# A change to a kernel

A Trainium2 kernel in raw Bass. Each change is traced through the code before it is run; then its result is given, and at the end why.

## The inputs

The reference program's inputs, by name, type and shape:

~~~text
x: float32 [4, 1024, 256]
ctx_1024: float32 [4, 64, 256]
mask_BxSxS2_ik1: int32 [4, 1024, 64]
L0_xattn_w_q: float32 [256, 256]
L0_xattn_b_q: float32 [256]
L0_xattn_w_k: float32 [256, 256]
L0_xattn_b_k: float32 [256]
L0_xattn_w_v: float32 [256, 256]
L0_xattn_b_v: float32 [256]
L0_xattn_w_o: float32 [256, 256]
L0_xattn_b_o: float32 [256]
L0_xattn_ln_gamma: float32 [256]
L0_xattn_ln_beta: float32 [256]
~~~

## The kernel

This version passes the check below. Lines that stand in the diff are not repeated here, as marked.

~~~python
from contextlib import ExitStack
import numpy as np
import concourse.bass as bass
from concourse import mybir
F32 = mybir.dt.float32
F32R = mybir.dt.float32r
I32 = mybir.dt.int32
ALU = mybir.AluOpType
ACT = mybir.ActivationFunctionType
AX_X = mybir.AxisListType.X
P = 128
BATCHES, QUERIES, KEYS, D = 4, 1024, 64, 256
HEADS = 16
DK = D // HEADS
CHUNK = 512
TILES = CHUNK // P
PER_BATCH = QUERIES // CHUNK
CHUNKS = BATCHES * PER_BATCH
PAIRS = HEADS // 2
PC = D // P
QB = 8
QN = CHUNK // QB
SCALE = float(DK) ** -0.5
BIG = 2.0 ** 100
# ... lines 25 to 31 stand in the diff
        def sb(name, shape, dt=F32):
            return ctx.enter_context(nc.sbuf_tensor(name, shape, dt))
        def bank(name, n=1):
            return ctx.enter_context(nc.psum_tensor(name, [P, n, 512], F32))
        def sem(name):
            return ctx.enter_context(nc.semaphore(name))
        con = sb("con", [P, CONSTS])
        bcol = sb("bcol", [P, 4])
        brow = sb("brow", [P, 4, D])
        ctx_t = sb("ctx_t", [P, PC, BATCHES, 2, KEYS])
        wq_sb = sb("wq_sb", [P, PC, D])
        wk_sb = sb("wk_sb", [P, PC, D])
        wv_sb = sb("wv_sb", [P, PC, D])
        wo_sb = sb("wo_sb", [P, PC, D])
        wq_h = sb("wq_h", [P, PC, D], F32R)
        wq_l = sb("wq_l", [P, PC, D], F32R)
        kt = sb("kt", [P, 2, BATCHES, KEYS])
        k_h = sb("k_h", [P, 2, BATCHES, KEYS], F32R)
        k_l = sb("k_l", [P, 2, BATCHES, KEYS], F32R)
        keys_mask = sb("keys_mask", [P, 2, 2, 2, 256], F32R)
        keys_low = sb("keys_low", [P, 2, 2, 2, 256], F32R)
        keys_max = sb("keys_max", [P, 2, 2, 2, 256], F32R)
        v_bd = sb("v_bd", [P, BATCHES, PAIRS, 32])
        xt_sb = sb("xt_sb", [P, 2, PC, CHUNK])
        xt_h = sb("xt_h", [P, 2, PC, CHUNK], F32R)
        xt_l = sb("xt_l", [P, 2, PC, CHUNK], F32R)
        m_sb = sb("m_sb", [KEYS, 2, CHUNK], I32)
        q_high = sb("q_high", [P, NQ, 2, 2, CHUNK], F32R)
        q_low = sb("q_low", [P, NQ, 2, 2, CHUNK], F32R)
        nmax = sb("nmax", [P, 2, TILES, HEADS])
        probs = sb("probs", [P, NP_, CHUNK])
        cx = sb("cx", [P, 2, 2, CHUNK])
        den_sb = sb("den_sb", [P, 2, CHUNK])
        den_t = sb("den_t", [P, 2, QN])
        rec_t = sb("rec_t", [P, 2, QN])
        rec = sb("rec", [P, 2, 2, CHUNK])
        cn = sb("cn", [P, 2, 2, CHUNK])
        x_sb = sb("x_sb", [P, 3, TILES, D])
        xb = sb("xb", [P, 3, TILES, D])
        res = sb("res", [P, 2, TILES, D])
        stat = sb("stat", [P, 2, TILES, 6])
        mv = sb("mv", [P, 2, TILES, 2])
        veps = sb("veps", [P, 2, TILES])
        rstd = sb("rstd", [P, 2, TILES])
        nmean = sb("nmean", [P, 2, TILES])
        shift = sb("shift", [P, 2, TILES])
        half_neg = sb("half_neg", [P, TILES])
        y = sb("y", [P, 2, TILES, D])
        rec_dram = nc.dram_tensor("rec_dram", (2, P, QN), F32, kind="Internal").ap()
        ps_max = bank("ps_max", 2)
        ps_s = bank("ps_s", 2)
        ps_c = bank("ps_c")
        ps_d = bank("ps_d")
        ps_q = bank("ps_q")
        ps_o = bank("ps_o")
        in_con, in_ctx, in_wk, in_wq, in_wv, in_wo, in_rows = (sem(n) for n in (
            "in_con", "in_ctx", "in_wk", "in_wq", "in_wv", "in_wo", "in_rows"))
        in_xt = [sem(f"in_xt{i}") for i in range(2)]
        in_mask = [sem(f"in_mask{i}") for i in range(2)]
        in_x = [sem(f"in_x{i}") for i in range(3)]
        k_done, v_done = sem("k_done"), sem("v_done")
        q_done, max_done, turn_done = sem("q_done"), sem("max_done"), sem("turn_done")
        s_done, pv_done, o_done = sem("s_done"), sem("pv_done"), sem("o_done")
# ... lines 95 to 107 stand in the diff
        stored = [sem(f"stored{i}") for i in range(2)]
        def region(p):
# ... lines 110 to 115 stand in the diff
        def _(sp):
            def load_xt(c):
                if c >= 2:
                    sp.wait_ge(xl_done, c - 1)
                    sp.wait_ge(xh_done, c - 1)
                sp.dma_start(xt_sb[:, c % 2], xT[c]).then_inc(in_xt[c % 2], 16)
            def load_mask(c):
                if c >= 2:
                    sp.wait_ge(mask_done, 2 * (c - 1))
                sp.dma_start(m_sb[:, c % 2], maskT[c]).then_inc(in_mask[c % 2], 16)
            def load_x(c):
                if c >= 3:
                    sp.wait_ge(xb_done, c - 2)
                sp.dma_start(x_sb[:, c % 3], x[c]).then_inc(in_x[c % 3], 16)
            def spread_denominators(c):
                sp.wait_ge(den_done, c + 1)
                if c >= 2:
                    sp.wait_ge(rec_done, c - 1)
                for quad in range(4):
                    sp.dma_start(den_t[32 * quad:32 * quad + 32, c % 2],
                                 den_sb[32 * quad:32 * quad + 4, c % 2].rearrange("r (b n) -> r b n", b=QB)
                                 ).then_inc(den_in[c % 2], 16)
            def broadcast_reciprocals(c):
                sp.wait_ge(rec_done, c + 1)
                if c >= 2:
                    sp.wait_ge(cn_done, 2 * (c - 1))
                sp.dma_start(rec_dram[c % 2], rec_t[:, c % 2]).then_inc(rec_out[c % 2], 16)
                sp.wait_ge(rec_out[c % 2], 16 * (c // 2 + 1))
                for j in range(2):
                    sp.dma_start(rec[:, c % 2, j],
                                 rec_dram[c % 2].rearrange("(g j b) n -> g j (b n)", j=2, b=QB)[:, j]
                                 .unsqueeze(1).to_broadcast([8, DK, CHUNK])).then_inc(rec_in[c % 2], 16)
# ... lines 148 to 167 stand in the diff
                if step + 1 < CHUNKS:
                    load_x(step + 1)
                if 0 <= step - 2 < CHUNKS:
                    spread_denominators(step - 2)
                if 0 <= step - 2 < CHUNKS:
                    broadcast_reciprocals(step - 2)
                if 0 <= step - 4 < CHUNKS:
                    store(step - 4)
            store(CHUNKS - 1)
            for c in (CHUNKS - 2, CHUNKS - 1):
                sp.wait_ge(stored[c % 2], 16 * (c // 2 + 1))
        @block.tensor
        def _(pe):
            def project_keys():
                pe.wait_ge(in_ctx, 16)
                pe.wait_ge(in_wk, 16)
                for j in range(2):
                    for d in range(PC):
                        mm = pe.matmul(ps_max[:, j, 0:256], wk_sb[:, d, j * P:(j + 1) * P],
                                       ctx_t[:, d, :, 0, :], start=d == 0, stop=d == PC - 1)
                mm.then_inc(k_done, 1)
            def project_values():
# ... lines 190 to 196 stand in the diff
                pe.wait_ge(xh_done, c + 1)
                pe.wait_ge(xl_done, c + 1)
                n = 2 * c + j
# ... lines 200 to 229 stand in the diff
            def turn_max(c):
                pe.wait_ge(nm_done, TILES * (c + 1))
                if c >= 3:
                    pe.wait_ge(res_done, 2 * (c - 2))
                if c == 0:
                    pe.wait_ge(in_con, 32)
                for t in range(TILES):
                    mm = pe.transpose(ps_o[0:HEADS, 0, t * P:(t + 1) * P], nmax[:, c % 2, t],
                                      con[:, IDENT:IDENT + P])
                mm.then_inc(turn_done, 1)
            def scores(c, p):
# ... lines 241 to 252 stand in the diff
                          start=True, stop=False)
                pe.matmul(ps_s[:, k % 2], keys_low[:, s, half, j, lo:hi], q_high[:, c % NQ, half, j],
                          start=False, stop=False)
                if p == 0:
                    pe.wait_ge(neg_done, 2 * (c + 1))
                pe.matmul(ps_s[:, k % 2], keys_max[:, s, half, j, lo:hi], q_low[:, c % NQ, half, j],
                          start=False, stop=True).then_inc(s_done, 1)
            def values(k):
                c, p = divmod(k, PAIRS)
# ... lines 262 to 267 stand in the diff
                          start=True, stop=True)
                if p == 0 and c >= 1:
                    pe.wait_ge(den_done, c)
                pe.matmul(ps_d[32 * quad:32 * quad + 32, 0], con[:, ONES + 32 * j:ONES + 32 * j + 32],
                          probs[:, k % NP_], start=j == 0, stop=j == 1,
                          skip_group_check=True).then_inc(pv_done, 1)
            def output(c, i):
                if c == 0 and i == 0:
                    pe.wait_ge(in_wo, 16)
                pe.wait_ge(cn_done, 2 * (c + 1))
                if i == 0:
                    pe.wait_ge(res_done, 2 * c) if c else None
                    pe.wait_ge(neg_done, 2 * min(c + 3, CHUNKS))
                else:
                    pe.wait_ge(res_done, 2 * c + 1)
                for t in range(2):
                    for j in range(PC):
                        mm = pe.matmul(ps_o[:, 0, t * 256:t * 256 + 256],
# ... lines 286 to 313 stand in the diff
                        output(step - 3, 1)
        @block.scalar
        def _(act):
            def high_x(c):
                act.wait_ge(in_xt[c % 2], 16 * (c // 2 + 1))
                if c >= 2:
                    act.wait_ge(q_done, 2 * (c - 1))
                act.activation(xt_h[:, c % 2], xt_sb[:, c % 2], ACT.Copy).then_inc(xh_done, 1)
            def high_queries(c, j):
                act.wait_ge(q_done, 2 * c + j + 1)
# ... lines 324 to 352 stand in the diff
                    act.wait_ge(pv_done, k - NP_ + 1)
# ... lines 354 to 361 stand in the diff
                    o = 64 * (1 - half)
                    act.activation(q_low[o:o + HEADS, c % NQ, half],
                                   ps_o[0:HEADS, 0].unsqueeze(1).to_broadcast([HEADS, 2, CHUNK]),
                                   ACT.Copy).then_inc(neg_done, 1)
            def context_out(c, j):
                act.wait_ge(pv_done, PAIRS * c + 4 * j + 4)
                if c >= 2:
                    act.wait_ge(cn_done, 2 * (c - 1))
                act.activation(cx[:, c % 2, j], ps_c[:, 0], ACT.Copy).then_inc(cx_done, 1)
            def denominators_out(c):
                act.wait_ge(pv_done, PAIRS * (c + 1))
                if c >= 2:
                    act.wait_ge(den_in[c % 2], 16 * DEN_DMAS * (c // 2))
                act.activation(den_sb[:, c % 2], ps_d[:, 0], ACT.Copy).then_inc(den_done, 1)
            def normalised(c, t):
                act.wait_ge(ln_done, 4 * (c + 1))
                if c >= 2:
                    act.wait_ge(stored[c % 2], 16 * (c // 2))
                act.activation(y[:, c % 2, t], res[:, c % 2, t], ACT.Identity, bias=shift[:, c % 2, t:t + 1],
                               scale=rstd[:, c % 2, t:t + 1]).then_inc(y_done, 1)
# ... lines 382 to 396 stand in the diff
                    if slot == 0 and 0 <= last < CHUNKS:
                        context_out(last, 1)
# ... lines 399 to 410 stand in the diff
                        normalised(norm, slot - 4)
        @block.vector
        def _(dve):
            def low_x(c):
                dve.wait_ge(xh_done, c + 1)
                if c >= 2:
                    dve.wait_ge(q_done, 2 * (c - 1))
                dve.tensor_tensor(xt_l[:, c % 2], xt_sb[:, c % 2], xt_h[:, c % 2].bitcast(F32),
                                  ALU.subtract).then_inc(xl_done, 1)
            def mask_rows(c):
                dve.wait_ge(in_mask[c % 2], 16 * (c // 2 + 1))
                if c >= NQ:
                    dve.wait_ge(s_done, PAIRS * (c - NQ + 1))
                for half in range(2):
                    dve.tensor_scalar(q_high[rows(1 - half), c % NQ, half],
                                      m_sb[:, c % 2].unsqueeze(1).to_broadcast([KEYS, 2, CHUNK]),
                                      0.0, -BIG, ALU.is_equal, ALU.mult).then_inc(mask_done, 1)
            def low_queries(c, j):
                if c >= NQ:
# ... lines 430 to 436 stand in the diff
            def maxima(c, t):
# ... lines 438 to 457 stand in the diff
                    dve.wait_ge(rec_in[c % 2], 16 * REC_DMAS * (c // 2))
                dve.reciprocal(rec_t[:, c % 2], den_t[:, c % 2]).then_inc(rec_done, 1)
            def divide(c):
                dve.wait_ge(rec_in[c % 2], 16 * REC_DMAS * (c // 2 + 1))
                dve.wait_ge(cx_done, 2 * (c + 1))
                if c >= 2:
                    dve.wait_ge(o_done, 2 * (c - 1))
                for j in range(2):
                    dve.tensor_tensor(cn[:, c % 2, j], cx[:, c % 2, j], rec[:, c % 2, j],
                                      ALU.mult).then_inc(cn_done, 1)
            def residual(c, i):
                dve.wait_ge(o_done, 2 * c + i + 1)
                dve.wait_ge(xb_done, c + 1)
                if c >= 2:
                    dve.wait_ge(y_done, TILES * (c - 1))
                two = slice(2 * i, 2 * i + 2)
                dve.tensor_tensor(res[:, c % 2, two], ps_o[:, 0].rearrange("p (t d) -> p t d", t=2),
                                  xb[:, c % 3, two], ALU.add).then_inc(res_done, 1)
            def moments(c, i):
                n = 2 * c + i + 1
                dve.wait_ge(res_done, n)
                if c >= 2:
                    dve.wait_ge(ln_done, 4 * (c - 1))
                for t in (2 * i, 2 * i + 1):
                    dve.bn_stats(stat[:, c % 2, t], res[:, c % 2, t]).then_inc(bn_done, 1)
# ... lines 483 to 522 stand in the diff
                        moments(norm, 0)
# ... lines 524 to 535 stand in the diff
                        reciprocals(last)
                    if slot == 4 and front + 1 < CHUNKS:
# ... lines 538 to 549 stand in the diff
                pool.wait_ge(in_x[c % 3], 16 * (c // 3 + 1))
                if c >= 3:
# ... lines 552 to 557 stand in the diff
                if c >= 2:
                    pool.wait_ge(y_done, TILES * (c - 1))
                pool.tensor_scalar(veps[:, i], mv[:, i, :, 1], EPS, 1.0, ALU.add, ALU.mult).then_inc(ln_done, 1)
                pool.tensor_scalar(nmean[:, i], mv[:, i, :, 0], -1.0, 0.0, ALU.mult, ALU.add).then_inc(ln_done, 1)
                pool.wait_ge(ln_done, 4 * c + 2)
                pool.tensor_tensor(rstd[:, i], veps[:, i], half_neg[:], ALU.pow).then_inc(ln_done, 1)
                pool.wait_ge(ln_done, 4 * c + 3)
                pool.tensor_tensor(shift[:, i], nmean[:, i], rstd[:, i], ALU.mult).then_inc(ln_done, 1)
            def affine(c):
                i = c % 2
                pool.wait_ge(y_done, TILES * (c + 1))
                pool.tensor_tensor(y[:, i], y[:, i], brow[:, 2].unsqueeze(1).to_broadcast([P, TILES, D]),
                                   ALU.mult).then_inc(gam_done, 1)
# ... lines 571 to 587 stand in the diff
           L0_xattn_b_v, L0_xattn_w_o, L0_xattn_b_o, L0_xattn_ln_gamma, L0_xattn_ln_beta):
    import concourse.bacc as bacc
    from concourse.bass_utils import run_bass_kernel_spmd
    x, ctx, mask = (np.asarray(a) for a in (x, ctx_1024, mask_BxSxS2_ik1))
    def weight(w):
        return np.ascontiguousarray(np.asarray(w).T.reshape(PC, P, D).transpose(1, 0, 2))
    chunks = x.reshape(CHUNKS, CHUNK, D)
    consts = np.zeros((P, CONSTS), np.float32)
# ... lines 596 to 601 stand in the diff
    arrays = {
        "xT": np.ascontiguousarray(chunks.transpose(0, 2, 1).reshape(CHUNKS, PC, P, CHUNK).transpose(0, 2, 1, 3)),
        "x": np.ascontiguousarray(chunks.reshape(CHUNKS, TILES, P, D).transpose(0, 2, 1, 3)),
        "maskT": np.ascontiguousarray(mask.reshape(CHUNKS, CHUNK, KEYS).transpose(0, 2, 1)),
        "ctxT": np.ascontiguousarray(np.broadcast_to(
            ctx.transpose(2, 0, 1).reshape(PC, P, BATCHES, 1, KEYS), (PC, P, BATCHES, 2, KEYS)
        ).transpose(1, 0, 2, 3, 4)),
        "wq": weight(L0_xattn_w_q), "wk": weight(L0_xattn_w_k),
        "wv": weight(L0_xattn_w_v), "wo": weight(L0_xattn_w_o),
        "bias_cols": np.ascontiguousarray(np.concatenate(
            [np.asarray(b).reshape(PC, P).T for b in (L0_xattn_b_q, L0_xattn_b_k)], axis=1)),
        "bias_rows": np.stack([np.asarray(b) for b in (
            L0_xattn_b_v, L0_xattn_b_o, L0_xattn_ln_gamma, L0_xattn_ln_beta)])[None],
        "consts": consts,
    }
    nc = bacc.Bacc("TRN2", target_bir_lowering=False, num_devices=1)
    args = [nc.dram_tensor(n, a.shape, mybir.dt.from_np(a.dtype), kind="ExternalInput").ap()
            for n, a in arrays.items()]
    out = nc.dram_tensor("out", (CHUNKS, P, TILES, D), F32, kind="ExternalOutput").ap()
    build(nc, *args, out)
    r = run_bass_kernel_spmd(nc, [arrays], core_ids=[0])
    return r.results[0]["out"].transpose(0, 2, 1, 3).reshape(BATCHES, QUERIES, D)
~~~

## The check

Each version is built for the chip and then run in the instruction-level simulator with its race detector on. The run must end, and the outputs must be finite and agree with the reference within bounds. A version can fail by a data race, a semaphore race, a deadlock, NaN or inf, wrong values, a read of memory that it has not written, or a refusal by the build. The simulator fills memory that was never written with NaN and refuses most reads of bytes that still belong to an earlier tile.

## Change 1, to the kernel above

~~~diff
--- before.py
+++ after.py
@@ -25,7 +25,11 @@
 EPS = 1e-5
 NQ = 3
 NP_ = 3
-IDENT, ID64, BLOCK, ONES = 0, P, P + KEYS, P + KEYS + 4
+MAX_SLOTS = {0: (0, 2), 2: (0, 3), 5: (1, 0), 7: (1, 1)}
+FIRST_MAX_SLOTS = {0: (0, 0), 1: (0, 1), 2: (0, 2), 3: (0, 3), 5: (1, 0), 7: (1, 1)}
+Q_SLOTS = (0, 3)
+FIRST_Q_SLOTS = (1, 3)
+IDENT, ID64, HEAD, BLOCK, ONES = 0, P, P + KEYS, P + KEYS + 8, P + KEYS + 12
 CONSTS = ONES + 2 * 32
 def build(nc, xT, x, maskT, ctxT, wq, wk, wv, wo, bias_cols, bias_rows, consts, out):
     with ExitStack() as ctx:
@@ -95,13 +99,13 @@
         wqh_done, kh_done, kfix_done, kmax_done = sem("wqh_done"), sem("kh_done"), sem("kfix_done"), sem("kmax_done")
         xh_done, h_done, e_done, neg_done = sem("xh_done"), sem("h_done"), sem("e_done"), sem("neg_done")
         cx_done, den_done, y_done = sem("cx_done"), sem("den_done"), sem("y_done")
-        wql_done, kt_done, kl_done, kblk_done, vbd_done = (sem(n) for n in (
-            "wql_done", "kt_done", "kl_done", "kblk_done", "vbd_done"))
+        wql_done, kt_done, kblk_done, vbd_done = (sem(n) for n in (
+            "wql_done", "kt_done", "kblk_done", "vbd_done"))
         xl_done, mask_done, l_done, nm_done = sem("xl_done"), sem("mask_done"), sem("l_done"), sem("nm_done")
         rec_done, cn_done, res_done, bn_done, mv_done = (sem(n) for n in (
             "rec_done", "cn_done", "res_done", "bn_done", "mv_done"))
-        fill_done, xb_done, ln_done, gam_done, bet_done = (sem(n) for n in (
-            "fill_done", "xb_done", "ln_done", "gam_done", "bet_done"))
+        fill_done, kl_done, klow_done, xb_done, ln_done, gam_done, bet_done = (sem(n) for n in (
+            "fill_done", "kl_done", "klow_done", "xb_done", "ln_done", "gam_done", "bet_done"))
         den_in = [sem(f"den_in{i}") for i in range(2)]
         rec_out = [sem(f"rec_out{i}") for i in range(2)]
         rec_in = [sem(f"rec_in{i}") for i in range(2)]
@@ -110,6 +114,16 @@
             return p // 4, (p // 2) % 2, p % 2
         def rows(half):
             return slice(64 * half, 64 * half + 64)
+        def query_bank(n):
+            return {1: ps_d, 3: ps_c}.get(n, ps_q)
+        def max_bank(c, t):
+            return ps_s if c == 0 and t % 2 else ps_max
+        def next_batch(step):
+            b = step // PER_BATCH + 1
+            return b if step % PER_BATCH == PER_BATCH - 1 and b < BATCHES else None
+        def max_tiles(step, slot):
+            ahead = (FIRST_MAX_SLOTS if step == 1 else MAX_SLOTS).get(slot)
+            return (step + ahead[0], ahead[1]) if ahead and step + ahead[0] < CHUNKS else None
         REC_DMAS, DEN_DMAS = 2, 4
         block = ctx.enter_context(nc.Block())
         @block.sync
@@ -148,20 +162,23 @@
             def store(c):
                 sp.wait_ge(bet_done, c + 1)
                 sp.dma_start(out[c], y[:, c % 2]).then_inc(stored[c % 2], 16)
+            sp.dma_start(wq_sb[:], wq).then_inc(in_wq, 16)
+            load_xt(0)
             sp.dma_start(ctx_t[:], ctxT).then_inc(in_ctx, 16)
             sp.dma_start(wk_sb[:], wk).then_inc(in_wk, 16)
-            load_xt(0)
-            sp.dma_start(wq_sb[:], wq).then_inc(in_wq, 16)
             sp.dma_start(con[:], consts).then_inc(in_con, 16)
             sp.dma_start(bcol[:], bias_cols).then_inc(in_con, 16)
             load_mask(0)
+            load_xt(1)
             sp.dma_start(wv_sb[:], wv).then_inc(in_wv, 16)
             sp.dma_start(brow[:], bias_rows.to_broadcast([P, 4, D])).then_inc(in_rows, 16)
-            load_xt(1)
             load_mask(1)
+            load_xt(2)
+            load_mask(2)
             load_x(0)
             sp.dma_start(wo_sb[:], wo).then_inc(in_wo, 16)
-            for step in range(CHUNKS + 3):
+            load_x(1)
+            for step in range(1, CHUNKS + 3):
                 if step + 2 < CHUNKS:
                     load_xt(step + 2)
                     load_mask(step + 2)
@@ -190,7 +207,7 @@
                 pe.wait_ge(in_wv, 16)
                 for b in range(BATCHES):
                     for d in range(PC):
-                        mm = pe.matmul(ps_s[:, b // 2, (b % 2) * 256:(b % 2) * 256 + 256],
+                        mm = pe.matmul(ps_max[:, b // 2, (b % 2) * 256:(b % 2) * 256 + 256],
                                        ctx_t[:, d, b], wv_sb[:, d], start=d == 0, stop=d == PC - 1)
                 mm.then_inc(v_done, 1)
             def project_queries(c, j):
@@ -200,30 +217,35 @@
                 if n == 0:
                     pe.wait_ge(wqh_done, 1)
                     pe.wait_ge(wql_done, 1)
-                else:
-                    pe.wait_ge(l_done, 2 * n)
+                elif n not in (1, 3):
+                    pe.wait_ge(l_done, {2: 2, 4: 6}.get(n, 2 * n))
                 for d in range(PC):
                     for w, a in ((wq_h, xt_h), (wq_l, xt_h), (wq_h, xt_l)):
-                        mm = pe.matmul(ps_q[:, 0], w[:, d, j * P:(j + 1) * P], a[:, c % 2, d],
+                        mm = pe.matmul(query_bank(n)[:, 0], w[:, d, j * P:(j + 1) * P], a[:, c % 2, d],
                                        start=d == 0 and w is wq_h and a is xt_h,
                                        stop=d == PC - 1 and a is xt_l)
                 mm.then_inc(q_done, 1)
             def max_scores(c, t):
                 n = TILES * c + t
-                s = (c // PER_BATCH) % 2
+                b = c // PER_BATCH
+                s = b % 2
                 if t == 0:
                     pe.wait_ge(h_done, 4 * (c + 1))
                     pe.wait_ge(mask_done, 2 * (c + 1))
-                    pe.wait_ge(kblk_done, 4 * (c // PER_BATCH + 1))
-                    pe.wait_ge(kfix_done, 2)
-                    if n == 0:
+                    pe.wait_ge(kblk_done, 2 * (b + 1))
+                    pe.wait_ge(kfix_done, 2 if b == 0 else 8)
+                    if c == 0:
                         pe.wait_ge(kt_done, 2)
-                if n:
+                    if c == 1:
+                        pe.wait_ge(vbd_done, 2 * BATCHES)
+                if c:
                     pe.wait_ge(nm_done, n)
+                elif t >= 2:
+                    pe.wait_ge(nm_done, n - 1)
                 for half in range(2):
                     for j in range(2):
                         g = 2 * half + j
-                        mm = pe.matmul(ps_max[:, g // 2, (g % 2) * 256:(g % 2) * 256 + 256],
+                        mm = pe.matmul(max_bank(c, t)[:, g // 2, (g % 2) * 256:(g % 2) * 256 + 256],
                                        q_high[:, c % NQ, half, j, t * P:(t + 1) * P],
                                        keys_mask[:, s, half, j], start=True, stop=True)
                 mm.then_inc(max_done, 1)
@@ -241,12 +263,13 @@
                 k = PAIRS * c + p
                 j, half, pp = region(p)
                 s = (c // PER_BATCH) % 2
-                if k == 0:
-                    pe.wait_ge(vbd_done, 2 * BATCHES)
                 if k >= 2:
                     pe.wait_ge(e_done, k - 1)
                 if p == 0:
                     pe.wait_ge(kmax_done, 2 * (c // PER_BATCH + 1))
+                    pe.wait_ge(klow_done, 2 * (c // PER_BATCH + 1))
+                    if c == 0:
+                        pe.wait_ge(kfix_done, 4)
                     pe.wait_ge(l_done, 4 * (c + 1))
                 lo, hi = pp * P, pp * P + P
                 pe.matmul(ps_s[:, k % 2], keys_mask[:, s, half, j, lo:hi], q_high[:, c % NQ, half, j],
@@ -262,6 +285,9 @@
                 b = c // PER_BATCH
                 j, quad = p // 4, p % 4
                 pe.wait_ge(e_done, k + 1)
+                if k == 0:
+                    pe.wait_ge(vbd_done, 2 * BATCHES)
+                    pe.wait_ge(l_done, 8)
                 if quad == 0 and 2 * c + j >= 1:
                     pe.wait_ge(cx_done, 2 * c + j)
                 pe.matmul(ps_c[32 * quad:32 * quad + 32, 0], v_bd[:, b, p], probs[:, k % NP_],
@@ -286,28 +312,32 @@
                                        cn[:, c % 2, j, (2 * i + t) * P:(2 * i + t + 1) * P], wo_sb[:, j],
                                        start=j == 0, stop=j == PC - 1)
                 mm.then_inc(o_done, 1)
+            project_queries(0, 0)
             project_keys()
-            project_queries(0, 0)
             project_queries(0, 1)
-            project_values()
             max_scores(0, 0)
             max_scores(0, 1)
-            for step in range(CHUNKS + 3):
+            project_queries(1, 0)
+            max_scores(0, 2)
+            max_scores(0, 3)
+            project_queries(1, 1)
+            turn_max(0)
+            project_values()
+            for step in range(1, CHUNKS + 3):
                 front, back, last = step, step - 1, step - 2
+                q_slots = FIRST_Q_SLOTS if step == 1 else Q_SLOTS
                 for slot in range(PAIRS):
                     k = PAIRS * back + slot
                     if 0 <= back < CHUNKS:
                         scores(back, slot)
                     if 0 <= k - 1 < PAIRS * CHUNKS:
                         values(k - 1)
-                    if slot in (0, 3) and front + 1 < CHUNKS:
-                        project_queries(front + 1, slot // 3)
-                    if slot in (0, 2) and front < CHUNKS:
-                        max_scores(front, 2 + slot // 2)
+                    if slot in q_slots and front + 1 < CHUNKS:
+                        project_queries(front + 1, q_slots.index(slot))
+                    if max_tiles(step, slot):
+                        max_scores(*max_tiles(step, slot))
                     if slot == 4 and front < CHUNKS:
                         turn_max(front)
-                    if slot in (5, 7) and front + 1 < CHUNKS:
-                        max_scores(front + 1, (slot - 5) // 2)
                     if slot == 7 and 0 <= last < CHUNKS:
                         output(last, 0)
                     if slot == 1 and 0 <= step - 3 < CHUNKS:
@@ -324,29 +354,27 @@
                 if c >= NQ:
                     act.wait_ge(s_done, PAIRS * (c - NQ + 1))
                 for half in range(2):
-                    act.activation(q_high[rows(half), c % NQ, half, j], ps_q[rows(half), 0], ACT.Identity,
+                    act.activation(q_high[rows(half), c % NQ, half, j], query_bank(2 * c + j)[rows(half), 0], ACT.Identity,
                                    bias=bcol[rows(half), j:j + 1]).then_inc(h_done, 1)
-            def fixed_rows():
+            def fixed_mask_rows(s):
                 act.wait_ge(in_con, 32)
-                act.wait_ge(fill_done, 1)
                 for half in range(2):
                     other = rows(1 - half)
-                    id64 = con[other, ID64:ID64 + KEYS]
-                    for dst, src in (
-                        (keys_mask, id64.unsqueeze(1).to_broadcast([64, 8, KEYS])),
-                        (keys_max, id64[:, 8 * half:8 * half + 8].unsqueeze(2).to_broadcast([64, 8, KEYS])),
-                    ):
-                        for s in range(2):
-                            fixed = act.activation(dst[other, s, half].rearrange("p j (h k) -> p (j h) k", k=KEYS),
-                                                   src, ACT.Copy)
-                    fixed.then_inc(kfix_done, 1)
-            def max_blocks(b):
-                act.wait_ge(kblk_done, 4 * b + 4)
+                    act.activation(keys_mask[other, s, half].rearrange("p j (h k) -> p (j h) k", k=KEYS),
+                                   con[other, ID64:ID64 + KEYS].unsqueeze(1).to_broadcast([64, 8, KEYS]),
+                                   ACT.Copy).then_inc(kfix_done, 1)
+            def fixed_max_rows(s):
+                for half in range(2):
+                    other = rows(1 - half)
+                    act.activation(keys_max[other, s, half].rearrange("p j (h k) -> p (j h) k", k=KEYS),
+                                   con[other, ID64 + 8 * half:ID64 + 8 * half + 8].unsqueeze(2).to_broadcast([64, 8, KEYS]),
+                                   ACT.Copy).then_inc(kfix_done, 1)
+            def max_block(b, half):
+                act.wait_ge(kblk_done, 2 * b + half + 1)
                 if b >= 2:
                     act.wait_ge(s_done, PAIRS * PER_BATCH * (b - 1))
-                for half in range(2):
-                    act.activation(keys_max[rows(half), b % 2, half], keys_mask[rows(half), b % 2, half].bitcast(F32),
-                                   ACT.Copy).then_inc(kmax_done, 1)
+                act.activation(keys_max[rows(half), b % 2, half], keys_mask[rows(half), b % 2, half].bitcast(F32),
+                               ACT.Copy).then_inc(kmax_done, 1)
             def exponentials(k):
                 act.wait_ge(s_done, k + 1)
                 if k >= NP_:
@@ -354,8 +382,8 @@
                 act.activation(probs[:, k % NP_], ps_s[:, k % 2], ACT.Exp).then_inc(e_done, 1)
             def negative_max(c):
                 act.wait_ge(turn_done, c + 1)
-                if c == 0:
-                    act.wait_ge(fill_done, 2)
+                if c in (0, 2):
+                    act.wait_ge(fill_done, 2 if c == 0 else 4)
                 if c >= NQ:
                     act.wait_ge(s_done, PAIRS * (c - NQ + 1))
                 for half in range(2):
@@ -382,15 +410,22 @@
             act.wait_ge(in_wq, 16)
             act.activation(wq_h[:], wq_sb[:], ACT.Copy).then_inc(wqh_done, 1)
             high_x(0)
+            high_x(1)
+            high_queries(0, 0)
+            fixed_mask_rows(0)
             act.wait_ge(kt_done, 2)
             act.activation(k_h[:], kt[:], ACT.Copy).then_inc(kh_done, 1)
-            fixed_rows()
-            high_queries(0, 0)
+            fixed_max_rows(0)
             high_queries(0, 1)
-            max_blocks(0)
-            high_x(1)
-            for step in range(CHUNKS + 3):
+            max_block(0, 0)
+            max_block(0, 1)
+            high_queries(1, 0)
+            high_queries(1, 1)
+            negative_max(0)
+            high_x(2)
+            for step in range(1, CHUNKS + 3):
                 front, back, last, norm = step, step - 1, step - 2, step - 3
+                q_slots = FIRST_Q_SLOTS if step == 1 else Q_SLOTS
                 for slot in range(PAIRS):
                     if 0 <= back < CHUNKS:
                         exponentials(PAIRS * back + slot)
@@ -399,12 +434,15 @@
                         denominators_out(last)
                     if slot == 4 and 0 <= back < CHUNKS:
                         context_out(back, 0)
-                    if slot in (1, 4) and front + 1 < CHUNKS:
-                        high_queries(front + 1, slot // 4)
+                    if step == 1 and slot == 0:
+                        fixed_mask_rows(1)
+                        fixed_max_rows(1)
+                    if slot - 1 in q_slots and front + 1 < CHUNKS:
+                        high_queries(front + 1, q_slots.index(slot - 1))
                     if slot == 2 and front + 2 < CHUNKS:
                         high_x(front + 2)
-                    if slot == 3 and front % PER_BATCH == PER_BATCH - 1 and front // PER_BATCH + 1 < BATCHES:
-                        max_blocks(front // PER_BATCH + 1)
+                    if slot in (3, 6) and next_batch(step):
+                        max_block(next_batch(step), slot // 6)
                     if slot == 5 and front < CHUNKS:
                         negative_max(front)
                     if slot >= 4 and 0 <= norm < CHUNKS:
@@ -430,7 +468,7 @@
                     dve.wait_ge(s_done, PAIRS * (c - NQ + 1))
                 for half in range(2):
                     dve.wait_ge(h_done, 4 * c + 2 * j + half + 1)
-                    dve.scalar_tensor_tensor(q_low[rows(half), c % NQ, half, j], ps_q[rows(half), 0],
+                    dve.scalar_tensor_tensor(q_low[rows(half), c % NQ, half, j], query_bank(2 * c + j)[rows(half), 0],
                                              bcol[rows(half), j:j + 1],
                                              q_high[rows(half), c % NQ, half, j].bitcast(F32),
                                              ALU.add, ALU.subtract).then_inc(l_done, 1)
@@ -438,20 +476,18 @@
                 dve.wait_ge(max_done, TILES * c + t + 1)
                 if c >= 2:
                     dve.wait_ge(turn_done, c - 1)
-                dve.tensor_reduce(nmax[:, c % 2, t], ps_max[:].rearrange("p a (h k) -> p (a h) k", k=KEYS),
+                dve.tensor_reduce(nmax[:, c % 2, t], max_bank(c, t)[:].rearrange("p a (h k) -> p (a h) k", k=KEYS),
                                   AX_X, ALU.max, negate=True).then_inc(nm_done, 1)
-            def key_blocks(b):
+            def high_blocks(b, half):
                 if b >= 2:
                     dve.wait_ge(s_done, PAIRS * PER_BATCH * (b - 1))
-                for half in range(2):
-                    r = rows(half)
-                    pick = con[r, BLOCK:BLOCK + 4].unsqueeze(2).to_broadcast([64, 4, KEYS])
-                    for dst, src in ((keys_mask, k_h), (keys_low, k_l)):
-                        for j in range(2):
-                            blk = dve.tensor_tensor(dst[r, b % 2, half, j].rearrange("p (h k) -> p h k", k=KEYS),
-                                                    src[r, j, b].bitcast(F32).unsqueeze(1).to_broadcast([64, 4, KEYS]),
-                                                    pick, ALU.mult)
-                        blk.then_inc(kblk_done, 1)
+                r = rows(half)
+                for j in range(2):
+                    blk = dve.tensor_tensor(keys_mask[r, b % 2, half, j].rearrange("p (h k) -> p h k", k=KEYS),
+                                            k_h[r, j, b].bitcast(F32).unsqueeze(1).to_broadcast([64, 4, KEYS]),
+                                            con[r, BLOCK:BLOCK + 4].unsqueeze(2).to_broadcast([64, 4, KEYS]),
+                                            ALU.mult)
+                blk.then_inc(kblk_done, 1)
             def reciprocals(c):
                 dve.wait_ge(den_in[c % 2], 16 * DEN_DMAS * (c // 2 + 1))
                 if c >= 2:
@@ -483,40 +519,44 @@
                 dve.wait_ge(bn_done, 2 * n)
                 for t in (2 * i, 2 * i + 1):
                     dve.bn_aggr(mv[:, c % 2, t], stat[:, c % 2, t]).then_inc(mv_done, 1)
+            dve.wait_ge(wqh_done, 1)
+            dve.tensor_tensor(wq_l[:], wq_sb[:], wq_h[:].bitcast(F32), ALU.subtract).then_inc(wql_done, 1)
+            low_x(0)
+            low_x(1)
+            mask_rows(0)
+            dve.wait_ge(in_con, 32)
+            dve.wait_ge(fill_done, 2)
+            low_queries(0, 0)
             dve.wait_ge(k_done, 1)
-            dve.wait_ge(in_con, 32)
             for j in range(2):
                 dve.tensor_scalar(kt[:, j], ps_max[:, j, 0:256].rearrange("p (b k) -> p b k", k=KEYS),
                                   bcol[:, 2 + j:3 + j], SCALE, ALU.add, ALU.mult).then_inc(kt_done, 1)
-            dve.wait_ge(wqh_done, 1)
-            dve.tensor_tensor(wq_l[:], wq_sb[:], wq_h[:].bitcast(F32), ALU.subtract).then_inc(wql_done, 1)
-            low_x(0)
-            dve.wait_ge(kt_done, 2)
             dve.wait_ge(kh_done, 1)
-            dve.tensor_tensor(k_l[:], kt[:], k_h[:].bitcast(F32), ALU.subtract).then_inc(kl_done, 1)
-            mask_rows(0)
-            dve.wait_ge(kl_done, 1)
-            dve.wait_ge(fill_done, 1)
-            key_blocks(0)
+            high_blocks(0, 0)
+            high_blocks(0, 1)
+            low_queries(0, 1)
+            for t in range(TILES):
+                maxima(0, t)
+            dve.wait_ge(v_done, 1)
             dve.wait_ge(fill_done, 3)
-            low_queries(0, 0)
-            low_queries(0, 1)
-            dve.wait_ge(v_done, 1)
             dve.wait_ge(in_rows, 16)
             for b in range(BATCHES):
                 for h in range(2):
                     r = rows(h)
                     dve.tensor_tensor(
                         v_bd[r, b, :, 16 * h:16 * h + 16],
-                        ps_s[r, b // 2, (b % 2) * 256:(b % 2) * 256 + 256].rearrange(
+                        ps_max[r, b // 2, (b % 2) * 256:(b % 2) * 256 + 256].rearrange(
                             "k (p e) -> k p e", e=32)[:, :, 16 * h:16 * h + 16],
                         brow[r, 0].rearrange("k (p e) -> k p e", e=32)[:, :, 16 * h:16 * h + 16],
                         ALU.add).then_inc(vbd_done, 1)
-            maxima(0, 0)
-            maxima(0, 1)
-            low_x(1)
-            for step in range(CHUNKS + 3):
+            mask_rows(1)
+            low_queries(1, 0)
+            low_queries(1, 1)
+            low_x(2)
+            dve.wait_ge(fill_done, 4)
+            for step in range(1, CHUNKS + 3):
                 front, last, norm = step, step - 2, step - 3
+                q_slots = FIRST_Q_SLOTS if step == 1 else Q_SLOTS
                 for slot in range(PAIRS):
                     if slot == 0 and 0 <= norm < CHUNKS:
                         residual(norm, 0)
@@ -524,12 +564,12 @@
                     if slot == 2 and 0 <= norm < CHUNKS:
                         residual(norm, 1)
                         moments(norm, 1)
-                    if slot == 1 and front + 1 < CHUNKS:
+                    if slot - 1 == q_slots[0] and front + 1 < CHUNKS:
                         low_queries(front + 1, 0)
-                    if slot in (0, 2) and front < CHUNKS:
-                        maxima(front, 2 + slot // 2)
-                    if slot == 2 and front % PER_BATCH == PER_BATCH - 1 and front // PER_BATCH + 1 < BATCHES:
-                        key_blocks(front // PER_BATCH + 1)
+                    if slot < 5 and max_tiles(step, slot):
+                        maxima(*max_tiles(step, slot))
+                    if slot in (2, 3) and next_batch(step):
+                        high_blocks(next_batch(step), slot - 2)
                     if slot == 3 and front + 1 < CHUNKS:
                         mask_rows(front + 1)
                     if slot == 3 and 0 <= last < CHUNKS:
@@ -538,12 +578,12 @@
                         low_queries(front + 1, 1)
                     if slot == 5 and front + 2 < CHUNKS:
                         low_x(front + 2)
-                    if slot == 5 and front + 1 < CHUNKS:
-                        maxima(front + 1, 0)
+                    if slot == 5 and max_tiles(step, slot):
+                        maxima(*max_tiles(step, slot))
                     if slot == 6 and 0 <= last < CHUNKS:
                         divide(last)
-                    if slot == 7 and front + 1 < CHUNKS:
-                        maxima(front + 1, 1)
+                    if slot == 7 and max_tiles(step, slot):
+                        maxima(*max_tiles(step, slot))
         @block.gpsimd
         def _(pool):
             def with_bias(c):
@@ -552,6 +592,15 @@
                     pool.wait_ge(res_done, 2 * (c - 2))
                 pool.tensor_tensor(xb[:, c % 3], x_sb[:, c % 3],
                                    brow[:, 1].unsqueeze(1).to_broadcast([P, TILES, D]), ALU.add).then_inc(xb_done, 1)
+            def low_blocks(b):
+                if b >= 2:
+                    pool.wait_ge(s_done, PAIRS * PER_BATCH * (b - 1))
+                for j in range(2):
+                    pool.tensor_tensor(
+                        keys_low[:, b % 2, :, j].rearrange("p f (h k) -> p f h k", k=KEYS),
+                        k_l[:, j, b].bitcast(F32).unsqueeze(1).unsqueeze(1).to_broadcast([P, 2, 4, KEYS]),
+                        con[:, HEAD:HEAD + 8].rearrange("p (f h) -> p f h", f=2).unsqueeze(3)
+                        .to_broadcast([P, 2, 4, KEYS]), ALU.mult).then_inc(klow_done, 1)
             def deviations(c):
                 i = c % 2
                 pool.wait_ge(mv_done, TILES * (c + 1))
@@ -571,17 +620,25 @@
                 pool.wait_ge(gam_done, c + 1)
                 pool.tensor_tensor(y[:, i], y[:, i], brow[:, 3].unsqueeze(1).to_broadcast([P, TILES, D]),
                                    ALU.add).then_inc(bet_done, 1)
-            pool.memset(keys_low[:].bitcast(F32), 0.0).then_inc(fill_done, 1)
-            pool.memset(q_low[:].bitcast(F32), 0.0).then_inc(fill_done, 1)
+            pool.memset(half_neg[:], -0.5).then_inc(fill_done, 1)
+            pool.memset(q_low[:, 0:2].bitcast(F32), 0.0).then_inc(fill_done, 1)
             pool.memset(v_bd[:], 0.0).then_inc(fill_done, 1)
-            pool.memset(half_neg[:], -0.5).then_inc(fill_done, 1)
+            pool.memset(q_low[:, 2:NQ].bitcast(F32), 0.0).then_inc(fill_done, 1)
             pool.wait_ge(fill_done, 4)
+            pool.wait_ge(kt_done, 2)
+            pool.wait_ge(kh_done, 1)
+            pool.tensor_tensor(k_l[:], kt[:], k_h[:].bitcast(F32), ALU.subtract).then_inc(kl_done, 1)
+            pool.wait_ge(kl_done, 1)
+            pool.wait_ge(in_con, 32)
+            low_blocks(0)
             pool.wait_ge(in_rows, 16)
-            for step in range(CHUNKS + 3):
+            for step in range(1, CHUNKS + 3):
                 if 0 <= step - 1 < CHUNKS:
                     with_bias(step - 1)
                 if 0 <= step - 3 < CHUNKS:
                     deviations(step - 3)
+                if next_batch(step):
+                    low_blocks(next_batch(step))
                 if 0 <= step - 3 < CHUNKS:
                     affine(step - 3)
 def kernel(x, ctx_1024, mask_BxSxS2_ik1, L0_xattn_w_q, L0_xattn_b_q, L0_xattn_w_k, L0_xattn_b_k, L0_xattn_w_v,
@@ -596,6 +653,7 @@
     row = np.arange(P)
     consts[row, IDENT + row] = 1
     consts[row, ID64 + row % 64] = 1
+    consts[row, HEAD + row // DK] = 1
     consts[row, BLOCK + row % 64 // DK] = 1
     for j in range(2):
         consts[row, ONES + 32 * j + 2 * (row // 64) + j] = 1
~~~

### Trace

1. Hunks in order.
- Constants: `HEAD` (8 columns) goes in before `BLOCK`; slot tables appear.
- Semaphores: `klow_done` is new.
- Helpers: `query_bank` sends n=1 to `ps_d` and n=3 to `ps_c`; `max_bank` sends odd tiles of chunk 0 to `ps_s`; `next_batch` and `max_tiles` appear.
- SP: load order changes, with `load_xt(2)`, `load_mask(2)` and `load_x(1)` before a loop from 1.
- PE: values are projected into `ps_max`; query, maximum, score and value waits change; there is a new preamble.
- ACT: `fixed_rows` is split by slot, `max_blocks` is split by half, the preamble is reordered, and queries use the chosen bank.
- DVE: `key_blocks` becomes `high_blocks`, and the preamble is reordered.
- Pool: `low_blocks`, `k_l` and the fill order change. Host: `HEAD` is filled.

2. Can the SP preamble stall? `load_xt(2)` waits for xl_done and xh_done of 1, and these need `wq`, `xt0` and the weight split. `load_mask(2)` waits for mask_done 2. DVE reaches `mask_rows(0)` after `low_x(1)`, which needs `xt1`, issued earlier. Step 1 then loads xt 3, mask 3 and x 2; `load_mask(3)` needs mask_done 4, reached after `v_bd`, whose wv and rows loads are already issued. No cycle.

3. Are the borrowed query banks free?
- n=0 uses `ps_q`, n=1 `ps_d`, n=2 `ps_q` after l_done 2, n=3 `ps_c`, and n=4 `ps_q` after l_done 6.
- Low reads count 2, 4, 6, 8 for n=0..3, and each follows the ACT read through h_done. n=5 waits for 10 and n=6 for 12, which matches.
- `values(0)` first writes `ps_c` and `ps_d` after l_done 8. The banks are clear.

4. Are the maximum banks free in chunk 0?
- t=0 uses `ps_max` after kt_done 2, and t=1 uses `ps_s`.
- t=2 waits for nm_done 1 and t=3 for nm_done 2, each naming the previous reader of its bank.
- `turn_max(0)` waits for nm_done 4, so `project_values` may overwrite `ps_max`. `max_scores(1, 0)` waits for vbd_done 8, the last reader of that projection.
- Scores into `ps_s` follow nm_done 4 on PE. This also closes.

5. Step 1 schedule. PE takes tiles (1,0) to (1,3) at slots 0 to 3 and (2,0), (2,1) at slots 5 and 7. DVE takes the same six in that order. Queries of chunk 2 are at slots 1 and 3, high halves at ACT slots 2 and 4, low halves at DVE slots 2 and 4. n=5 needs l_done 10 from DVE slot 2, which precedes the `maxima(1, 2)` call, so the order is consistent. In step 2, (2,2) and (2,3) are at slots 0 and 2, followed by (3,0) and (3,1). At the end `max_tiles` drops chunk 8.

6. Key blocks. `kfix_done` reads 2 after mask slot 0, 4 after max slot 0, and 8 after both of slot 1. `max_scores` waits for 2 or 8, and `scores(0, 0)` for 4. `kblk_done` reaches 2(b+1). `low_blocks` writes all 128 partitions of `keys_low`, and `row // 16` selects one of 8 columns, so the other half gets finite zeros and the removed memset is not missed. Two increments per batch match `klow_done` 2(b+1). For b=2 the wait is s_done 16, which covers the last scores of batch 0.

7. Pool operands: `k_l`, `kt`, `k_h` and `con` are in SBUF, with waits kt_done 2, kh_done 1, kl_done 1 and in_con 32 first. The Trainium skill's GPSIMD page warns that consecutive Pool instructions are no barrier between cores; here kl_done is waited. `q_low[:, 0:2]` is cleared at fill_done 2 and slot 2 at 4; readers and writers wait for 2, then 4.

8. What went with `fixed_rows()` in the ACT preamble? It held `act.wait_ge(in_con, 32)` and ran before `high_queries(0, 0)`. The new order is `high_x(0)`, `high_x(1)`, `high_queries(0, 0)`, `fixed_mask_rows(0)`. Only the last holds the in_con wait.

9. `high_queries(0, 0)` reads `bias=bcol[rows(half), j:j + 1]`. Who writes these bytes? `sp.dma_start(bcol[:], bias_cols).then_inc(in_con, 16)`. Before that activation ACT waits for in_wq 16, in_xt0 16, in_xt1 16 and q_done 1. Inside the function the lines are q_done, then `if c >= NQ`, then the activation. None names in_con.

10. Does q_done 1 carry it? PE's `project_queries(0, 0)` waits for xh_done, xl_done, wqh_done and wql_done. On ACT these come from in_wq and in_xt. On DVE, wq_l, `low_x(0)`, `low_x(1)` and `mask_rows(0)` stand before `dve.wait_ge(in_con, 32)`. PE waits for in_con only in `turn_max(0)`, later. So no transitive path exists.

11. Does in_xt1 carry it? `load_xt(1)` is issued after the `bcol` load on the same SP queue. The Trainium skill's DMA page states that completion is not FIFO per issuing engine: a later DMA's full semaphore says nothing about an earlier DMA's remaining engines. Nor does SP wait on in_con between the two. The queue order does not close the question.

12. The DVE twin: `low_queries(0, 0)` also reads `bcol`, but in_con 32 stands just before it. The key bias read follows the same wait. Only ACT's read of column 0 is bare; `high_queries(0, 1)` comes after `fixed_mask_rows(0)`.

13. Weighing: banks, counts and loop order all close. What remains is a DMA write of `bcol` with no order against the first ACT query bias read. The small load will probably land in time, so values may be right, but the race detector should flag the pair. The doubt is whether the detector credits the later same-queue load seen by `high_x(1)`. The forecast is a data race on `bcol`.

Verdict before the run: it fails with a data race (chance of passing: 17 in 100).

### Result

The version passed the check.

## Why change 1 passed

A near version failed with a data race:

~~~text
RaceCondition: Serialization hazard (Pool instruction with Q7 core 0 reading SBUF partitions 64-79 then Pool instruction with Q7 core 4 reading SBUF partitions 64-79): the earlier instruction is Pool instruction #15 and engine Pool is only synchronized with Pool instructions through #11 when the current instruction issues; two Q7 cores both reading, or both writing, the same 16 SBUF partitions at the same time can corrupt data and hang the Pool engine (seen on trn2 hardware). Make the Pool engine wait for the earlier instruction's completion before it issues the current one.
Earlier instruction:
[cut]
~~~

From that version to this one (the hunks that bear on the fault; 4 others are left out):

~~~diff
--- before.py
+++ after.py
@@ -30,5 +30,5 @@
 Q_SLOTS = (0, 3)
 FIRST_Q_SLOTS = (1, 3)
-IDENT, ID64, BLOCK, ONES = 0, P, P + KEYS, P + KEYS + 4
+IDENT, ID64, HEAD, BLOCK, ONES = 0, P, P + KEYS, P + KEYS + 8, P + KEYS + 12
 CONSTS = ONES + 2 * 32
 def build(nc, xT, x, maskT, ctxT, wq, wk, wv, wo, bias_cols, bias_rows, consts, out):
@@ -594,12 +596,10 @@
                 if b >= 2:
                     pool.wait_ge(s_done, PAIRS * PER_BATCH * (b - 1))
-                for half in range(2):
-                    r = rows(half)
-                    for j in range(2):
-                        blk = pool.tensor_tensor(keys_low[r, b % 2, half, j].rearrange("p (h k) -> p h k", k=KEYS),
-                                                 k_l[r, j, b].bitcast(F32).unsqueeze(1).to_broadcast([64, 4, KEYS]),
-                                                 con[r, BLOCK:BLOCK + 4].unsqueeze(2).to_broadcast([64, 4, KEYS]),
-                                                 ALU.mult)
-                    blk.then_inc(klow_done, 1)
+                for j in range(2):
+                    pool.tensor_tensor(
+                        keys_low[:, b % 2, :, j].rearrange("p f (h k) -> p f h k", k=KEYS),
+                        k_l[:, j, b].bitcast(F32).unsqueeze(1).unsqueeze(1).to_broadcast([P, 2, 4, KEYS]),
+                        con[:, HEAD:HEAD + 8].rearrange("p (f h) -> p f h", f=2).unsqueeze(3)
+                        .to_broadcast([P, 2, 4, KEYS]), ALU.mult).then_inc(klow_done, 1)
             def deviations(c):
                 i = c % 2
@@ -623,8 +623,7 @@
             pool.memset(half_neg[:], -0.5).then_inc(fill_done, 1)
             pool.memset(q_low[:, 0:2].bitcast(F32), 0.0).then_inc(fill_done, 1)
-            pool.memset(keys_low[:].bitcast(F32), 0.0).then_inc(fill_done, 1)
             pool.memset(v_bd[:], 0.0).then_inc(fill_done, 1)
             pool.memset(q_low[:, 2:NQ].bitcast(F32), 0.0).then_inc(fill_done, 1)
-            pool.wait_ge(fill_done, 5)
+            pool.wait_ge(fill_done, 4)
             pool.wait_ge(kt_done, 2)
             pool.wait_ge(kh_done, 1)
@@ -655,4 +654,5 @@
     consts[row, IDENT + row] = 1
     consts[row, ID64 + row % 64] = 1
+    consts[row, HEAD + row // DK] = 1
     consts[row, BLOCK + row % 64 // DK] = 1
     for j in range(2):
~~~

The easiest place to break was the Pool handover after `low_blocks`. The near version looped over halves and used `keys_low[r, ...]`, so half 1 started at partition 64. Counted from the operand's start, core 0 then read partitions 64-79. A following full-height Pool instruction reads those partitions with core 4, and nothing on Pool waited for the earlier one. Likely that pair is the last half-1 multiply and `with_bias(0)`; the message does not name it. The rule comes from the message and the settled core counting.

This version writes `keys_low[:, b % 2, :, j]` from `k_l[:, j, b]`, starting at partition 0 over all 128. Every printed Pool compute operand now has that map, so each core keeps its own partitions. `consts[row, HEAD + row // DK] = 1` keeps the values right: the eight columns select one head and write zeros elsewhere, replacing the removed `keys_low` memset.

The bare `bcol` read is covered too. `high_x(1)` waits for the full `in_xt[1]` before `high_queries(0, 0)`. `load_xt(1)` follows the `bcol` load on SP and spans 128 partitions, hence k = 16 by the DMA page. Each engine's increment is strongly ordered after that engine's earlier writes, so sixteen of them cover `bcol`. That the detector uses this reasoning is an inference from the pass.

On a chip. No chip run of this version is shown, and a pass in the simulator leaves that open.

The trace in hindsight. Step 11 went wrong: "a later DMA's full semaphore says nothing about an earlier DMA's remaining engines". The DMA page says this of a later k = 1 DMA. The trace never computed k for `load_xt(1)`. Its slowest dimension is 128 on both sides, so all 16 engines post, each after its earlier writes, `bcol` among them. Steps 9 and 10 are right that no wait names `in_con` and that PE carries none; step 13 inherits the error by calling the read a race. The passing version has that bare read and no fault there.

Step 7 checked only read-after-write between Pool instructions. It did not compare start partitions, the risk that the near version met. The full-partition operands that step 6 noticed for `keys_low` would have closed it. The other recounted numbers hold: `nm_done`, `l_done`, `kfix_done`, `klow_done` and s_done 16.

To carry over. When a wait on an earlier DMA is dropped but a later same-queue DMA is awaited in full, work out the later one's k: 16 covers the earlier writes on every engine, fewer may not. When partition-sliced work moves to Pool, compare the start partitions of neighbouring Pool instructions, reads included.
